# A change to a kernel

A Trainium2 kernel in raw Bass. Each change is traced through the code before it is run; then its result is given, and at the end why.

## The inputs

From the reference program:

~~~python
kernel_name = 'mk_prb_d1_jaxref_r8_3d8673'
~~~

The reference program's inputs, by name, type and shape:

~~~text
L0_attn_x: float32 [2, 1024, 256]
L0_attn_qkv_w: float32 [16, 48]
L0_attn_conv_w0: float32 [8, 1, 3, 3]
L0_attn_conv_b0: float32 [8]
L0_attn_conv_w1: float32 [8, 1, 3, 3]
L0_attn_conv_b1: float32 [8]
L0_attn_proj_w: float32 [16, 16]
L0_attn_proj_b: float32 [16]
L0_attn_ln_w: float32 [16]
L0_attn_ln_b: float32 [16]
L0_ffn_gate_weight: float32 [16, 256]
L0_ffn_e_score_correction_bias: float32 [16]
L0_ffn_gate_proj: float32 [16, 176, 256]
L0_ffn_up_proj: float32 [16, 176, 256]
L0_ffn_down_proj: float32 [16, 256, 176]
L0_ffn_shared_gate_w: float32 [352, 256]
L0_ffn_shared_up_w: float32 [352, 256]
L0_ffn_shared_down_w: float32 [256, 352]
~~~

## The kernel

This version passes the check below. Parts that the changes do not touch are left out, as marked.

~~~python
from contextlib import ExitStack
import concourse.bass as bass
from concourse import mybir
F32 = mybir.dt.float32
F32R = mybir.dt.float32r
I32 = mybir.dt.int32
ALU = mybir.AluOpType
ACT = mybir.ActivationFunctionType
AX = mybir.AxisListType
P = 128
B = 2
ROWS = 1024
H = 256
KT = H // P
T = B * ROWS
C = 16
TOK = H // C
# ... lines 18 to 20 left out
TOP = 6
# ... lines 22 to 24 left out
NBLK = 4
BT = T // NBLK
TILES = BT // P
SHARED = -(-SI // P)
UNITS = SHARED * NBLK
# ... lines 30 to 33 left out
NT = T * TOP // P + NE - 1
RT = NT + 1
KEEP = 8
REC = KT * 2 * I + 2 * H
XW = H + NE
RING = 7
LEAD = 4
LANES = 6
FLIGHT_AHEAD, FLIGHT = 2, 3
PACED = 40
YRING = 4
# ... lines 45 to 47 left out
MARKS = (5, 9, 12, 14, 15, 16)
PARTS = 7
READY = {0: MARKS[0] * TOP, MARKS[0] * TOP - NE + 1: MARKS[1] * TOP, MARKS[1] * TOP - NE + 1: TOK * TOP}
DONE = {first: min(mark * TOP + NE - 1, NT) for first, mark in zip((0,) + MARKS[1:], MARKS[1:])}
# ... lines 52 to 68 left out
XCHUNKS = ((0, 4), (4, 10), (10, 16))
# ... lines 70 to 75 left out
XN_OUT_AT = 32
FULL = T * TOP // P
PADS_AT = 2
PROJECTIONS_AT = {91 + j: (j,) for j in range(8)}
PROJECTION_WEIGHTS_AT = range(85, 89)
NORM_AT = 100
GROUPS = ((0, 3), (3, 6), (6, 9), (9, 12), (12, 14), (14, 15), (15, 16))
# ... lines 83 to 93 stand in the diff
    return sum(last - first for first, last, _ in (FETCHES[m] for m in range(n + 1) if place_of(m) == place_of(n)))
def quota_until(t):
    return min(sum(WINDOW_OPS) - AHEAD, 7 * min(t, SENT_BY) // 4 + (19 * max(t - SENT_BY, 0) + 9) // 10)
def attention_quota(t):
    return quota_until(t + 1) - quota_until(t)
def late_jobs(s):
    if s not in range(5):
# ... lines 101 to 109 left out
class Tally:
    def __init__(self):
        self.n = 0
    def add(self, k=1):
        self.n += k
    def value(self):
        return self.n
def build(nc, x, wall, wexp, consts, out):
    ctx = ExitStack()
    with ctx:
        cursor = [16512]
        def at(name, shape, dt=F32, offset=None):
            size = 4
            for n in shape[1:]:
                size *= n
            if offset is None:
                offset = cursor[0]
                cursor[0] += -(-size // 32) * 32
            return nc.alloc_sbuf_tensor_at(name, shape, dt, offset=offset)
        def sem(name):
# ... lines 130 to 136 stand in the diff
        upto_c = at("upto_c", [P, NE, TOK], F32R, prod_at + 1792 * 4)
        sc = at("sc", [P, HD * P])
        cst = at("cst", [P, CONSTS])
        ident = at("ident", [P, P])
        mask8 = at("mask8", [P, WIN])
        stats = at("stats", [P, TOK, 6])
        mv = at("mv", [P, TOK, 2])
        rstd = at("rstd", [P, TOK])
        expo = at("expo", [P, 8])
        idle = at("idle", [P, 1])
        gw = at("gw", [P, KT, 2 * NE], F32R)
        lane_f = at("lane_f", [P, 1])
        slot_i = at("slot_i", [P, KEEP * TOK], I32)
# ... lines 150 to 155 stand in the diff
        spare = at("spare", [P, WIDE * H], F32, blk_at)
        assert cursor[0] == blk_at + 4 * WIDE * H
        q_at = cursor[0]
        qkv = at("qkv", [P, 2 * B * COMBO])
        after_q, cursor[0] = cursor[0], q_at + 2 * COMBO * 4
        raw_at = cursor[0]
        raw = at("raw", [P, SHARED, WTILE])
# ... lines 163 to 165 left out
        zrow = at("zrow", [P, XW])
        assert cursor[0] <= after_q, cursor[0] - after_q
        cursor[0] = after_q
        xrow = at("xrow", [P, C * XW])
# ... lines 170 to 173 left out
        xg = at("xg", [P, RING, XW])
        assert cursor[0] <= t_at + T * 4
        cursor[0] = t_at + T * 4
        y_s = at("y_s", [P, YRING, H])
# ... lines 178 to 187 left out
        gat = at("gat", [P, FEW - 1, WIDE * H])
# ... lines 189 to 193 left out
        sil_at = cursor[0]
        sil = at("sil", [P, SILS, BT])
        in_lo = at("in_lo", [P, SILS, BT], F32R, sil_at)
        lt = at("lt", [2 * NE, LTS, 2 * P], F32, sil_at)
        both = at("both", [2 * NE, NE])
        tri = at("tri", [P, P], F32R)
        all1 = at("all1", [P, P], F32R)
# ... lines 201 to 206 stand in the diff
        guA = [ctx.enter_context(nc.psum_tensor(f"gate{i}", [P, BT], F32)) for i in range(2)]
        guB = [ctx.enter_context(nc.psum_tensor(f"up{i}", [P, BT], F32)) for i in range(2)]
        ps_y = ctx.enter_context(nc.psum_tensor("ps_y", [P, TILES * H], F32))
        misc = [ctx.enter_context(nc.psum_tensor(f"misc{i}", [P, 512], F32)) for i in range(2)]
        x_in = [sem(f"x_in{i}") for i in range(len(XCHUNKS))]
        cst_in, xn_out = sem("cst_in"), sem("xn_out")
        tail_zeros, pads_ok, pad_zeros = sem("tail_zeros"), sem("pads_ok"), sem("pad_zeros")
        xn_in, out_sp, out_act, w_in, tail_in = sem("xn_in"), sem("out_sp"), sem("out_act"), sem("w_in"), sem("tail_in")
        raw_in = [sem(f"raw_in{i}") for i in range(SHARED)]
        sent = [sem(f"sent{i}") for i in range(LANES)]
# ... lines 217 to 223 stand in the diff
        lt_ps, lt_sb, both_ok, logit_ps, sig_ok = sem("lt_ps"), sem("lt_sb"), sem("both_ok"), sem("logit_ps"), sem("sig_ok")
        qkv_ps, qkv_ok, qkv_odd = sem("qkv_ps"), sem("qkv_ok"), sem("qkv_odd")
        tables, tri_ok, sel_ok, prefix_ps, ediag_ok, erow_ps, rows_ok = (
            sem("tables"), sem("tri_ok"), sem("sel_ok"), sem("prefix_ps"), sem("ediag_ok"), sem("erow_ps"), sem("rows_ok"))
        slots_ok, weights_ok, norm_ok = sem("slots_ok"), sem("weights_ok"), sem("norm_ok")
        wsplit_hi, wsplit_lo = sem("wsplit_hi"), sem("wsplit_lo")
        g_ps, u_ps, sil_ok, m_ok, ihi_ok, ilo_ok, ilo_dve = (
            sem("g_ps"), sem("u_ps"), sem("sil_ok"), sem("m_ok"), sem("ihi_ok"), sem("ilo_ok"), sem("ilo_dve"))
        d_ok, y_ok = sem("d_ok"), sem("y_ok")
        first_ps, second_ps, xt_sb, gate_ok, mid_ok, it_sb, y_sb = (
            sem("first_ps"), sem("second_ps"), sem("xt_sb"), sem("gate_ok"), sem("mid_ok"), sem("it_sb"), sem("y_sb"))
        step, sub_ok, exp_ok, att_ok, attx_ok = sem("step"), sem("sub_ok"), sem("exp_ok"), sem("att_ok"), sem("attx_ok")
        at_ps, at_sb, z_ps, z_sb, sq_ok = sem("at_ps"), sem("at_sb"), sem("z_ps"), sem("z_sb"), sem("sq_ok")
        var_ok, dev_ok = sem("var_ok"), sem("dev_ok")
        row = cst[:, C_ROW:CONSTS]
        begins = sc[:, 0:5 * (PARTS + 1) * NE].rearrange("p (n e) -> p n e", n=5)
        seg = sc[:, HD * P - TOK * NE:]
        begins_left = sc[:, 5 * (PARTS + 1) * NE:HD * P - TOK * NE]
        xw = xrow[:, :].rearrange("p (c w) -> p c w", w=XW)
# ... lines 243 to 245 left out
        SC, VAL, PAIR, GS, GR, BEAT, EIGHT, SUM, ONE, TWO = 0, 256, 512, 896, 960, 1024, 1280, 1408, 1536, 1792
        MORE, SAME, COUNT = 512, 768, 1024
        prodf = prod[:, :, :].rearrange("p a b -> p (a b)")
        def area(a, n):
            return prodf[:, a:a + n]
        def ce(a):
            return area(a, 256).rearrange("p (c e) -> p c e", e=NE)
# ... lines 253 to 256 left out
        places = [gat[:, i, :] for i in range(FEW - 1)] + [spare[:, :], sc[:, 0:WIDE * H]] + [prod[:, i, H:H + WIDE * H] for i in range(2)]
        def bank(n):
            return (misc[1][:, :], ps_y[:, 0:2 * H], ps_y[:, 2 * H:4 * H])[n % 3]
        def normed(engine, n):
            both = sum(m in SHARED_NORMS for m in range(n + 1))
            engine.wait_ge(xn_ok, 2 * (n + 1) - both)
            if n in SHARED_NORMS:
                engine.wait_ge(xn_odd, both)
        def lt_bank(n):
            return (guA[0], guA[1], guB[0], guB[1])[n % LTS][0:2 * NE, 0:2 * P]
        def job_bank(n):
            if FIRST_JOBS <= n < EARLY_JOBS:
                return misc[1][:, :]
            if n < FIRST_JOBS:
                return (misc[1][:, :], ps_y[:, 0:2 * H], ps_y[:, 2 * H:4 * H])[n % 3]
            return (misc[1][:, :], misc[0][:, :], ps_y[:, 0:2 * H], ps_y[:, 2 * H:4 * H])[n % 4]
# ... lines 273 to 280 left out
        def landed(engine, lanes, n):
            for i, lane in enumerate(lanes):
                if len(range(i, n, LANES)):
                    engine.wait_ge(lane, 16 * len(range(i, n, LANES)))
        def zero_tiles(engine, t0, t1, done):
            engine.dma_start(xs_dram[t0 * P:t1 * P, :].rearrange("(t p) w -> p t w", p=P),
                             zrow[:, :].unsqueeze(1).to_broadcast([P, t1 - t0, XW])).then_inc(done, 16)
        def zero_pads(engine, queue, quads):
            engine.wait_ge(pads_ok, 1)
            engine.wait_ge(tail_zeros, 16)
            regs = [engine.alloc_register(f"pad_at{quads[0]}_{i}") for i in range(4)]
            for e in quads:
                queue.load(regs, pad_row[0:1, e:e + 4])
                for reg in regs:
                    row0 = queue.snap(reg, min_val=0, max_val=NT * P)
                    engine.dma_start(xs_dram[bass.ds(row0, P), :], zrow[:, :]).then_inc(pad_zeros, 16)
        def zeros_left(engine):
            engine.wait_ge(tail_zeros, 16)
            engine.wait_ge(pad_zeros, 16 * NE)
        def load_x(engine, n, b_of):
            c0, c1 = XCHUNKS[n]
            for run, b, r in lane_runs():
                if b == b_of:
                    engine.dma_start(yacc[run, c0 * H:c1 * H].rearrange("p (c w) -> p c w", w=H),
                                     x[b].rearrange("(c r) w -> r c w", c=C)[r, c0:c1, :]).then_inc(x_in[n], 16)
# ... lines 306 to 312 stand in the diff
                                     yacc[run, c0 * H:c1 * H].rearrange("p (c w) -> p c w", w=H)).then_inc(done, 16)
        block = ctx.enter_context(nc.Block())
        @block.sync
        def _(sp):
            for n in range(len(XCHUNKS)):
                load_x(sp, n, 0)
                if n == 1:
                    sp.dma_start(cst[:, :], consts).then_inc(cst_in, 16)
            for m in range(SHARED):
                sp.dma_start(raw[:, m, :], wall[m]).then_inc(raw_in[m], 16)
            sp.wait_ge(zeros, 1)
            zero_tiles(sp, FULL, NT + 1, tail_zeros)
            for e in range(TAIL):
                sp.dma_start(wrec[:, e * REC:(e + 1) * REC], wexp[:, e * REC:(e + 1) * REC]).then_inc(w_in, 16)
            zero_pads(sp, nc.sync, range(0, NE // 2, 4))
            sp.wait_ge(d_ok, UNITS)
# ... lines 329 to 334 stand in the diff
            def load_tile(t):
                if t in READY:
                    landed(sp, sent, READY[t])
                if t >= RING:
                    sp.wait_ge(mid_ok, t - RING + 1)
# ... lines 340 to 346 stand in the diff
                if t + LEAD < NT:
                    load_tile(t + LEAD)
                if t >= 3:
                    store_tile(t - 3)
                if t - XN_OUT_AT in range(2 * 4):
                    run, b, r = lane_runs()[t - XN_OUT_AT]
                    sp.dma_start(by_lane(xn_dram, b, r), xw[run, :, 0:H]).then_inc(xn_out, 16)
                if XN_AT <= t < XN_AT + 2 * 4:
                    sp.wait_ge(attx_ok, 16)
                    sp.wait_ge(xn_out, 16 * 8)
                    run, b, r = lane_runs()[t - XN_AT]
                    sp.dma_start(xn2[run, :], xn_dram[ROWS * b:ROWS * (b + 1), :].rearrange("(k m) w -> k (m w)", m=TOK)[r]
                                 ).then_inc(xn_in, 16)
            for i in range(len(OUT_CHUNKS)):
                store_out(sp, i, 0, out_sp)
            sp.wait_ge(out_sp, 16 * 4 * len(OUT_CHUNKS))
            for i in range(YRING):
                sp.wait_ge(put[i], 16 * len(range(i, NT, YRING)))
        @block.gpsimd
        def _(pool):
            nc.gpsimd.memset(ident[:, :], 0.0).then_inc(gen, 1)
            nc.gpsimd.memset(mask8[:, :], 1.0).then_inc(gen, 1)
            nc.gpsimd.memset(expo[:, :], -0.5).then_inc(gen, 1)
            nc.gpsimd.memset(zrow[:, :], 0.0).then_inc(zeros, 1)
            pool.wait_ge(gen, 3)
            nc.gpsimd.affine_select(out=ident[:, :], in_=ident[:, :], compare_op=ALU.not_equal, fill=1.0, base=0,
# ... lines 373 to 378 left out
            def power(q):
                c0, c1 = XCHUNKS[q]
                pool.wait_ge(stat, q + 1)
                nc.gpsimd.tensor_tensor(rstd[:, c0:c1], mv[:, c0:c1, 1], expo[:, 0:c1 - c0], ALU.pow).then_inc(rstd_ok, 1)
                pool.wait_ge(rstd_ok, q + 1)
                nc.gpsimd.tensor_tensor(mv[:, c0:c1, 0], mv[:, c0:c1, 0], rstd[:, c0:c1], ALU.mult).then_inc(shift_ok, 1)
# ... lines 385 to 414 left out
            for n in range(TOK * TOP):
                c, k = divmod(n, TOP)
                if n % (4 * TOP) == 0:
                    pool.wait_ge(slots_ok, c // 4 + 1)
                landed_one = n - (FLIGHT_AHEAD if n < PACED else FLIGHT)
                if landed_one >= 0:
                    pool.wait_ge(sent[landed_one % LANES], 16 * (landed_one // LANES + 1))
                if (n - PACED) * 3 // 5 > 0:
                    pool.wait_ge(mid_ok, (n - PACED) * 3 // 5)
                o = c * KEEP + k
                nc.gpsimd.indirect_dma_start(xs_dram[0:DONE[max(d for d in DONE if d <= c)] * P, :],
                                             bass.IndirectOffsetOnAxis(slot_i[:, o:o + 1], 0), xw[:, c, :], None
                                             ).then_inc(sent[n % LANES], 16)
# ... lines 428 to 445 stand in the diff
                act.wait_ge(raw_in[m], 16)
                nc.scalar.activation(w_hi[:, m, :], raw[:, m, :], ACT.Copy).then_inc(wsplit_hi, 1)
            def norm(n):
                act.wait_ge(shift_ok, [q for q in range(len(XCHUNKS)) if XCHUNKS[q][0] <= 2 * n][-1] + 1)
                for c in (2 * n,) if n in SHARED_NORMS else (2 * n, 2 * n + 1):
                    nc.scalar.activation(xw[:, c, 0:H], yacc[:, c * H:(c + 1) * H], ACT.Identity, bias=mv[:, c, 0:1],
# ... lines 452 to 501 left out
            nc.scalar.activation(area(SC, 256), misc[0][:, 0:TOK * NE], ACT.Sigmoid).then_inc(sig_ok, 1)
            for u in range(UNITS):
                first, second, last = late_jobs(u - 2)
                silu(u)
                for n in range(FIRST_JOBS) if u == 1 else first:
# ... lines 507 to 516 left out
            act.wait_ge(rows_ok, 2)
# ... lines 518 to 535 left out
            def result(t):
                if t + 2 in EXP_AT and t:
                    act.wait_ge(y_sb, t)
                act.wait_ge(second_ps, rounds(t, 3))
                if t >= YRING:
                    act.wait_ge(put[t % YRING], 16 * (t // YRING))
                elif t == 0:
                    act.wait_ge(qkv_ps, QKV_JOBS)
                nc.scalar.activation(y_s[:, t % YRING, :], ps_y[:, t % 2 * 2 * H:t % 2 * 2 * H + H], ACT.Copy).then_inc(y_sb, 1)
            def late_step(t):
                for b, piece in ATTX_AT.get(t, ()):
                    bt, br = divmod(b, 2)
                    if (b, piece) == (0, 0):
                        act.wait_ge(xn_out, 16 * 8)
                        landed(act, sent, TOK * TOP)
# ... lines 551 to 559 left out
                for j in TRANSPOSES_AT.get(t, ()):
                    bt, i = divmod(j, WIN)
                    act.wait_ge(at_ps, j + 1)
                    for l in range(2):
                        src = misc[j % 2][:, 0:2 * P].rearrange("p (h c a l) -> p l h c a", h=2, a=4, l=2)[:, l]
# ... lines 565 to 571 left out
                for j in PROJECTIONS_AT.get(t, ()):
                    act.wait_ge(z_ps, j + 1)
                    nc.scalar.activation(xrow[:, j * 512:(j + 1) * 512], misc[j % 2][:, :], ACT.Square).then_inc(sq_ok, 1)
# ... lines 575 to 578 left out
            for t in range(NT + 3):
                if t < NT:
                    gate(t)
                if 2 <= t < NT + 2 and t - 1 not in EXP_AT:
# ... lines 583 to 585 left out
                else:
                    if t >= 3:
                        result(t - 3)
                    if t + 2 < NT:
# ... lines 590 to 595 left out
        def _(pe):
            pe.wait_ge(masks, 1)
            for _ in range(WARM_UP):
                nc.tensor.matmul(guA[0][:, 0:P], ident[:, :], ident[:, :], start=True, stop=True)
            def transposes(n):
# ... lines 601 to 603 left out
                for i in range(2):
                    for k in range(KT):
                        o = (i * KT + k) * P
                        last = nc.tensor.transpose(bank(n)[:, o:o + P], xw[:, 2 * n + i, k * P:(k + 1) * P], ident[:, :])
# ... lines 608 to 618 left out
            def logits_back(n):
# ... lines 620 to 622 left out
                for i in range(2):
                    c = 2 * n + i
                    last = nc.tensor.matmul(misc[0][:, c * NE:(c + 1) * NE], lt[:, n % LTS, i * P:(i + 1) * P], both[:, :],
                                            start=True, stop=True, skip_group_check=True)
                last.then_inc(logit_ps, 1)
            def qkv_job(n):
                bt, i, jh = job(n)
                if n == 0:
                    pe.wait_ge(blk_ok, 1)
                    pe.wait_ge(lo_ok, VISITS)
                if n < FIRST_JOBS:
                    before = n - 3
                elif n < EARLY_JOBS:
                    before = n - 1 if n > FIRST_JOBS else FIRST_JOBS - 3
                else:
# ... lines 638 to 643 stand in the diff
                    if on_vector(before):
                        pe.wait_ge(qkv_odd, (before - EARLY_JOBS) // 4 + 1)
                    else:
                        pe.wait_ge(qkv_ok, before + 1 - max(before + 1 - EARLY_JOBS, 0) // 4)
                for q, (xs, ws) in enumerate(((xT_hi, blk_hi), (xT_lo, blk_hi), (xT_hi, blk_lo))):
                    last = nc.tensor.matmul(job_bank(n)[:, 0:3 * C * WIN], xs[:, jh, 2 * i + bt:T:16], ws[:, :], start=(q == 0), stop=(q == 2))
                last.then_inc(qkv_ps, 1)
            def prefix():
                pe.wait_ge(tri_ok, 1)
                wide = TOK * NE
                pe.wait_ge(sel_ok, 1)
                nc.tensor.matmul(misc[0][:, 0:wide], tri[:, :], selm[:, :], start=True, stop=False, skip_group_check=True)
                pe.wait_ge(sel_ok, 2)
                nc.tensor.matmul(misc[0][:, NE:wide].rearrange("p (c e) -> p c e", e=NE), all1[:, :],
                                 upto_c[:, :, 0:TOK - 1].rearrange("p e c -> p c e"), start=False, stop=True, skip_group_check=True)
                for n, mark in enumerate(MARKS):
                    last = nc.tensor.matmul(misc[0][:, wide + n * NE:wide + (n + 1) * NE], all1[:, :], upto_c[:, :, mark - 1],
                                            start=True, stop=True, skip_group_check=True)
                last.then_inc(prefix_ps, 1)
            def expert_rows():
# ... lines 664 to 669 stand in the diff
                    pe.wait_ge(m_ok, u - 1)
                else:
                    pe.wait_ge(lt_sb, VISITS)
                pe.wait_ge(lo_ok, VISITS if b else 2)
                pe.wait_ge(wsplit_lo, tile + 1)
                for a, (ps, done) in enumerate(((guA[u % 2], g_ps), (guB[u % 2], u_ps))):
                    for k in range(KT):
# ... lines 677 to 683 left out
            def down(u):
                tile, b = u % SHARED, u // SHARED
                first, final = tile == 0, tile == SHARED - 1
                if first and b:
                    pe.wait_ge(y_ok, b)
# ... lines 689 to 695 left out
                for t in range(TILES):
                    for q, (xs, ws) in enumerate(((in_hi[:, u % 2, :], w_hi), (in_hi[:, u % 2, :], w_lo), (in_lo[:, u % SILS, :], w_hi))):
                        last = nc.tensor.matmul(ps_y[:, t * H:(t + 1) * H], xs[:, t * P:(t + 1) * P],
                                                ws[:, tile, UP:WTILE], start=(first and q == 0 and t % 2 == 0),
                                                stop=(final and q == 2), skip_group_check=True)
                last.then_inc(d_ok, 1)
            for n in range(VISITS):
                transposes(n)
                if n == 1:
                    for _ in range(KEEP_WARM):
                        nc.tensor.matmul(guB[1][:, 0:P], ident[:, :], ident[:, :], start=True, stop=True)
# ... lines 707 to 719 left out
            prefix()
            for s in range(UNITS):
                if s + 2 < UNITS:
                    gate_up(s + 2, s)
                down(s)
                for n in late_jobs(s)[2]:
# ... lines 726 to 731 stand in the diff
                    pe.wait_ge(xt_sb, t - 1)
                for k in range(KT):
                    last = nc.tensor.transpose(guB[t % 2][:, k * P:(k + 1) * P], xg[:, t % RING, k * P:(k + 1) * P], ident[:, :])
                return last
            def gate_up_tile(t, record):
                pe.wait_ge(xt_sb, t + 1)
# ... lines 738 to 743 left out
            def middle(t):
                pe.wait_ge(mid_ok, t + 1)
                if t >= 2:
                    pe.wait_ge(y_sb, t - 1)
                elif t == 0:
                    pe.wait_ge(qkv_ok, QKV_JOBS - EARLY_JOBS // 4)
                    pe.wait_ge(qkv_odd, EARLY_JOBS // 4)
                for k in range(2):
                    o = t % 2 * 2 * H + H + k * P
                    last = nc.tensor.transpose(ps_y[0:HALF, o:o + P], inter_s[:, t % 2, k * HALF:(k + 1) * HALF], ident[:, :])
# ... lines 754 to 760 left out
            def transpose_attention(j):
# ... lines 762 to 765 left out
                for h in range(2):
                    a0 = bt * 2048 + i * 256 + h * P
                    last = nc.tensor.transpose(misc[j % 2][:, h * P:(h + 1) * P], xrow[:, a0:a0 + P], ident[:, :])
                last.then_inc(at_ps, 1)
            def project(j):
# ... lines 771 to 775 left out
                nc.tensor.matmul(misc[j % 2][:, :], ones[:, :], prow[:, :].unsqueeze(1).to_broadcast([2, 4, P]),
                                 start=True, stop=False, skip_group_check=True)
                for c in range(4):
                    last = nc.tensor.matmul(misc[j % 2][:, c * P:(c + 1) * P], attT[:, 2 * j + c // 2, c % 2], pblk[:, :],
                                            start=False, stop=True, skip_group_check=True)
                last.then_inc(z_ps, 1)
            pe.wait_ge(rows_ok, 2)
            sets = [[pe.alloc_register(f"w_of{s}_{i}") for i in range(4)] for s in range(2)]
# ... lines 784 to 791 left out
            for t in range(NT + 3):
                if t < NT:
                    if t % 4 == 0:
                        group = sets[t // 4 % 2]
                        nc.tensor.load(group, w_row[0:1, t:t + 4])
                        for i in range(4):
                            held[t + i] = nc.tensor.snap(group[i], min_val=0, max_val=(NE - 1) * REC)
                    last = gate_up_tile(t, held[t])
                if 2 <= t <= NT + 1:
                    last = middle(t - 2)
                if t <= NT + 1:
# ... lines 803 to 805 left out
                if t + 2 < NT:
                    last = columns(t + 2)
                last.then_inc(second_ps, 1)
                for j in TRANSPOSES_AT.get(t, ()):
                    transpose_attention(j)
                for j in PROJECTIONS_AT.get(t, ()):
                    project(j)
        @block.vector
        def _(dve):
            mine = Tally()
            def do(ins):
                ins.then_inc(step, 1)
                mine.add()
            def settle(but=0):
                dve.wait_ge(step, mine.value() - but)
# ... lines 821 to 823 left out
            def norms(q):
                c0, c1 = XCHUNKS[q]
                dve.wait_ge(x_in[q], 16 * 8)
                for j in range(c0, c1):
                    do(nc.vector.bn_stats(stats[:, j, :], yacc[:, j * H:(j + 1) * H]))
                settle()
                for j in range(c0, c1):
                    do(nc.vector.bn_aggr(mv[:, j, :], stats[:, j, :]))
                settle()
                do(nc.vector.tensor_scalar(mv[:, c0:c1, 0], mv[:, c0:c1, 0], -1.0, None, ALU.mult))
                nc.vector.tensor_scalar_add(mv[:, c0:c1, 1], mv[:, c0:c1, 1], LN_EPS).then_inc(stat, 1)
# ... lines 835 to 841 left out
            def norm(n):
                dve.wait_ge(shift_ok, [q for q in range(len(XCHUNKS)) if XCHUNKS[q][0] <= 2 * n][-1] + 1)
                c = 2 * n + 1
                nc.vector.tensor_scalar(xw[:, c, 0:H], yacc[:, c * H:(c + 1) * H], rstd[:, c:c + 1], mv[:, c, 0:1], ALU.mult, ALU.add
                                        ).then_inc(xn_odd, 1)
            def sum_of_both():
                dve.wait_ge(masks, 1)
                nc.vector.tensor_tensor(both[:, :], ident[0:2 * NE, 0:NE], ident[0:2 * NE, NE:2 * NE], ALU.add).then_inc(both_ok, 1)
# ... lines 850 to 855 left out
            def qkv_weights():
                dve.wait_ge(masks, 2)
                blk = area(PAIR, 3 * C * WIN)
# ... lines 859 to 865 left out
            def projection_weights():
                for a, part in enumerate((cst[:, C_PROJ:C_PROJ + C], row[:, R_PB:R_PB + C])):
                    mean = stats[:, 0, a:a + 1]
                    settle()
                    do(nc.vector.tensor_reduce(mean, part, AX.X, ALU.add))
# ... lines 871 to 878 left out
                do(nc.vector.tensor_scalar(ones[:, :], ident[0:2, :], 0.0, 1.0, ALU.mult, ALU.add))
# ... lines 880 to 884 left out
                do(nc.vector.tensor_scalar(hi_row, prow[:, 0:C].bitcast(F32), ident[0:2, 0:1], None, ALU.mult))
                settle()
                do(nc.vector.tensor_scalar(lo_row, lo_row, ident[0:2, 1:2], None, ALU.mult))
# ... lines 888 to 895 left out
            def ranks(values, n, dst):
                beats = area(BEAT, TOK * n * n).rearrange("p (c e f) -> p c e f", c=TOK, e=n)
                for e in range(n):
                    mine_e = values[:, :, e:e + 1]
                    if e:
                        do(nc.vector.tensor_tensor(beats[:, :, e, 0:e], values[:, :, 0:e],
                                                   mine_e.to_broadcast([P, TOK, e]), ALU.is_ge))
                    else:
                        settle()
                    do(nc.vector.tensor_tensor(beats[:, :, e, e:n], values[:, :, e:n],
                                               mine_e.to_broadcast([P, TOK, n - e]), ALU.is_gt))
                    yield
                settle()
                do(nc.vector.tensor_reduce(dst, beats, AX.X, ALU.add))
                yield
            def eights(values):
                settle()
                for c in range(TOK):
                    do(nc.vector.max(area(EIGHT + c * KEEP, KEEP), values[:, c, :]))
                    if c % 4 == 3:
                        yield
            def routing():
                dve.wait_ge(tri_ok, 1)
                dve.wait_ge(sig_ok, 1)
                do(nc.vector.tensor_tensor(ce(VAL), ce(SC), row[:, R_BIAS:R_BIAS + NE].unsqueeze(1).to_broadcast([P, TOK, NE]),
                                           ALU.add))
                yield
                v = area(VAL, 256).rearrange("p (n f) -> p n f", f=4)
                pr = area(PAIR, 384).rearrange("p (n s) -> p n s", s=6)
# ... lines 925 to 930 left out
                do(nc.vector.tensor_reduce(area(GS, 64), pr, AX.X, ALU.max))
                yield
                gr = area(GR, 64)
                for _ in ranks(area(GS, 64).rearrange("p (c g) -> p c g", g=4), 4, gr.rearrange("p (c g) -> p c g", g=4)):
# ... lines 935 to 940 left out
                for _ in eights(ce(VAL)):
                    yield
                sixth = area(EIGHT, KEEP * TOK).rearrange("p (c k) -> p c k", k=KEEP)[:, :, TOP - 1:TOP].to_broadcast([P, TOK, NE])
# ... lines 944 to 948 left out
                do(nc.vector.tensor_reduce(area(SUM, TOK), ce(MORE), AX.X, ALU.add))
                do(nc.vector.tensor_tensor_scan(area(COUNT, 256), seg[:, :], area(SAME, 256), 0.0, ALU.mult, ALU.add))
                yield
                tt(ce(COUNT), ce(COUNT), area(SUM, TOK).unsqueeze(2).to_broadcast([P, TOK, NE]), ALU.add)
                settle()
                do(nc.vector.scalar_tensor_tensor(area(SAME, 256), area(COUNT, 256), TOP + 0.5, area(SAME, 256), ALU.is_lt, ALU.mult))
                yield
                settle()
                nc.vector.tensor_tensor(selm[:, 0:TOK * NE], area(MORE, 256), area(SAME, 256), ALU.add).then_inc(sel_ok, 1)
                yield
                chosen = selm[:, 0:TOK * NE].bitcast(F32)
                total, comb = area(SUM, TOK), ce(ONE)
                dve.wait_ge(sel_ok, 1)
                by_expert = area(COUNT, 256)
                do(nc.vector.tensor_tensor(by_expert.rearrange("p (e c) -> p c e", c=TOK), ce(MORE), ce(SAME), ALU.add))
# ... lines 964 to 969 left out
                do(nc.vector.tensor_reduce(total, comb, AX.X, ALU.add))
# ... lines 971 to 975 left out
                nc.vector.scalar_tensor_tensor(xw[:, :, H:XW], comb, 2.5, total.unsqueeze(2).to_broadcast([P, TOK, NE]), ALU.mult,
                                               ALU.mult).then_inc(weights_ok, 1)
                yield
                counts = misc[0][:, TOK * NE:(TOK + len(MARKS)) * NE]
# ... lines 980 to 985 left out
                do(nc.vector.tensor_scalar(whole[:, :], whole[:, :], 7, None, ALU.logical_shift_right))
# ... lines 987 to 998 left out
                do(nc.vector.tensor_scalar(tiles[:, NE:PARTS * NE], upto[:, NE:PARTS * NE], float(P), None, ALU.mult))
                settle(1)
                do(nc.vector.tensor_scalar(shift[:, NE:2 * NE], shift[:, NE:2 * NE], float(P), 1.0, ALU.mult, ALU.add))
                settle()
                do(nc.vector.tensor_scalar(work[:, later], work[:, later], float(P), None, ALU.mult))
# ... lines 1004 to 1009 left out
                do(nc.vector.tensor_scalar(base, upto[0:1, PARTS * NE:], 1.0, float(P), ALU.max, ALU.mult))
                tt(inner, inner, work[0:1, later], ALU.mult)
                settle()
                do(nc.vector.tensor_reduce(end, inner.rearrange("p (n e) -> p e n", e=NE), AX.X, ALU.add))
# ... lines 1014 to 1018 left out
                def every(ap, n):
                    return ap[:, n * NE:(n + 1) * NE].unsqueeze(1).to_broadcast([P, TOK, NE])
                dve.wait_ge(weights_ok, 1)
                pos = misc[0][:, 0:TOK * NE].rearrange("p (c e) -> p c e", e=NE)
# ... lines 1023 to 1046 left out
                tt(area(TWO, 256), area(TWO, 256), chosen, ALU.mult)
                yield
                settle()
                for c in range(TOK):
                    do(nc.vector.max(area(EIGHT + c * KEEP, KEEP), ce(TWO)[:, c, :]))
                    if c % 4 == 3:
                        some = slice((c - 3) * KEEP, (c + 1) * KEEP)
                        settle()
# ... lines 1055 to 1060 stand in the diff
                do(nc.vector.tensor_reduce(one, tiles[:, every_part], AX.X, ALU.add))
                settle()
                do(nc.vector.tensor_scalar(whole[:, 0:1], one, -1.0, None, ALU.add))
                settle()
                do(nc.vector.tensor_scalar(whole[:, 1:2], whole[:, 0:1], NE - 1, None, ALU.bitwise_and))
                settle()
                do(nc.vector.tensor_copy(one, whole[:, 1:2]))
                settle()
                nc.vector.tensor_scalar(ediag[:, :], ident[:, :], one, None, ALU.mult).then_inc(ediag_ok, 1)
                yield
            def tile_experts():
                dve.wait_ge(weights_ok, 1)
# ... lines 1073 to 1078 stand in the diff
                nc.vector.tensor_tensor(sil[:, u % SILS, :], guB[u % 2][:, :], sil[:, u % SILS, :], ALU.mult).then_inc(m_ok, 1)
            def lo(u):
                dve.wait_ge(ihi_ok, u + 1)
                nc.vector.tensor_tensor(in_lo[:, u % SILS, :], sil[:, u % SILS, :], in_hi[:, u % 2, :].bitcast(F32), ALU.subtract
                                        ).then_inc(ilo_dve, 1)
            def y_sum(b):
                dve.wait_ge(d_ok, SHARED * (b + 1))
                for j in range(TILES):
                    c = TILES * b + j
                    acc = yacc[:, c * H:(c + 1) * H]
                    last = nc.vector.scalar_tensor_tensor(acc, ps_y[:, j * H:(j + 1) * H], row[:, R_LNB + c:R_LNB + c + 1], acc,
                                                          ALU.add, ALU.add)
                    if j + 1 < TILES:
                        do(last)
                last.then_inc(y_ok, 1)
# ... lines 1094 to 1115 left out
            def attention():
                kwq = "p (k w q) -> p k w q"
                for b in range(2 * B):
# ... lines 1119 to 1147 left out
                    do(nc.vector.tensor_reduce(tm, st, AX.X, ALU.max))
# ... lines 1149 to 1165 left out
                    do(nc.vector.tensor_reduce(rs, st, AX.X, ALU.add))
# ... lines 1167 to 1172 left out
                    def value(n, but):
                        pk = sk[:, n].rearrange("p (w q) -> p w q", q=WIN)
                        vk = vv.rearrange("p (d w k) -> p k d w", d=HD, k=WIN)[:, n]
                        tt(prod[:, n % 2, :].rearrange("p (d w q) -> p d w q", d=HD, q=WIN),
                           pk.unsqueeze(1).to_broadcast([P, HD, 16, WIN]), vk.unsqueeze(3).to_broadcast([P, HD, 16, WIN]),
                           ALU.mult, but)
                    for n in range(0, WIN, 2):
                        value(n, 1 if n else 0)
                        yield
                        value(n + 1, 1)
# ... lines 1183 to 1205 left out
            def tile_result(t):
                if t:
                    dve.wait_ge(y_sb, t)
                dve.wait_ge(second_ps, rounds(t, 3))
                if t >= YRING:
                    dve.wait_ge(put[t % YRING], 16 * (t // YRING))
                nc.vector.tensor_copy(y_s[:, t % YRING, :], ps_y[:, t % 2 * 2 * H:t % 2 * 2 * H + H]).then_inc(y_sb, 1)
# ... lines 1213 to 1215 left out
            def projected(j):
                dve.wait_ge(sq_ok, j + 1)
                nc.vector.tensor_tensor(Zt[:, 32 * j:32 * j + 32, :], misc[j % 2][:, :].rearrange("p (t c) -> p t c", c=C),
                                        row[:, R_LNW:R_LNW + C].unsqueeze(1).to_broadcast([P, 32, C]), ALU.mult).then_inc(z_sb, 1)
                do(nc.vector.tensor_reduce(var[:, 32 * j:32 * j + 32],
                                           xrow[:, j * 512:(j + 1) * 512].rearrange("p (t c) -> p t c", c=C), AX.X, ALU.add))
            def normalise():
# ... lines 1223 to 1238 left out
                for b in range(NBLK):
                    some = slice(TILES * b, TILES * b + TILES)
                    part = Zt[:, :, some]
                    acc = yacc[:, b * 1024:(b + 1) * 1024].rearrange("p (c t) -> p c t", c=TILES)
                    tt(part, part, dev.unsqueeze(2).to_broadcast([P, 2 * P, TILES]), ALU.mult)
                    yield
# ... lines 1245 to 1250 stand in the diff
                    yield
            sums, parts = Tally(), Tally()
            def add_results(n):
                first, last, _ = FETCHES[n]
                acc = yacc[:, first * H:last * H]
                dve.wait_ge(got[place_of(n)], 16 * fetched(n))
                if sums.value():
                    dve.wait_ge(added, sums.value())
                if parts.value():
                    dve.wait_ge(norm_ok, parts.value())
                nc.vector.tensor_tensor(acc, acc, places[place_of(n)][:, 0:(last - first) * H], ALU.add).then_inc(added, 1)
                sums.add()
            route = routing()
            heads = attention()
            for u in range(-1, UNITS):
                if u >= 0:
                    mult(u)
                for _ in range(ROUTE_PLAN.get(u, 0)):
                    next(route, None)
                if u > LO_POOL:
                    lo(u - 1)
                if u == UNITS - 1:
                    lo(u)
                if u >= SHARED + 1 and (u - 1) % SHARED == 0:
                    y_sum(u // SHARED - 1)
# ... lines 1276 to 1284 stand in the diff
                next(heads)
            assert AHEAD == sum(HEADS_PLAN.values()) + EARLY_JOBS // 4
            dve.wait_ge(qkv_ps, QKV_JOBS)
            late = normalise()
            weights = projection_weights()
            sets = [[dve.alloc_register(f"weight_of{s}_{i}") for i in range(4)] for s in range(2)]
            dve.wait_ge(rows_ok, 2)
            for t in range(NT):
                if t % 4 == 0:
                    group = sets[t // 4 % 2]
                    nc.vector.load(group, e_row[0:1, t:t + 4])
                    held = [nc.vector.snap(r, min_val=H, max_val=H + NE - 1) for r in group]
# ... lines 1297 to 1300 left out
                    if t >= 3:
                        tile_result(t - 3)
                    tile_columns(t + 2)
                for _ in range(attention_quota(t)):
                    next(heads)
                if t in PROJECTION_WEIGHTS_AT:
# ... lines 1307 to 1321 stand in the diff
    import numpy as np
    import concourse.bacc as bacc
    from concourse.bass_utils import run_bass_kernel_spmd as run
    a = {k: np.asarray(v) for k, v in inputs.items()}
    def tiles_up(w):
        w = np.concatenate([w, np.zeros((-len(w) % P, H), w.dtype)])
# ... lines 1328 to 1350 left out
    args = [nc.dram_tensor(k, v.shape, mybir.dt.from_np(v.dtype), kind="ExternalInput").ap() for k, v in arrays.items()]
    o = nc.dram_tensor("out", (B, ROWS, H), F32, kind="ExternalOutput").ap()
# ... lines 1353 to 1355 left out
~~~

## The check

Each version is built for the chip and then run in the instruction-level simulator with its race detector on. The run must end, and the outputs must be finite and agree with the reference within bounds. A version can fail by a data race, a semaphore race, a deadlock, NaN or inf, wrong values, a read of memory that it has not written, or a refusal by the build. The simulator fills memory that was never written with NaN and refuses most reads of bytes that still belong to an earlier tile.

## Change 1, to the kernel above

~~~diff
--- before.py
+++ after.py
@@ -83,11 +83,11 @@
 WIDE = 3
 FETCHES = tuple((first, last, k) for first, last in GROUPS for k in range(TOP))
 FEW, PLACES = 4, 7
-ADD_AT = {}
-for _n in range(24):
-    ADD_AT.setdefault(76 + 14 * _n // 9, []).append(_n)
+COUNTED = 4
+OWN = COUNTED * TOP
+TOPS_AT, COUNTS_AT = 8, 10
 def place_of(n):
-    return n % FEW if n < 2 * FEW else n % PLACES
+    return n % FEW if n < OWN else n % PLACES
 def before_at(n):
     return next((m for m in range(n - 1, -1, -1) if place_of(m) == place_of(n)), None)
 def fetched(n):
@@ -130,7 +130,6 @@
             return ctx.enter_context(nc.semaphore(name))
         xn_dram = nc.dram_tensor("xn_dram", [T, H], F32).ap()
         xs_dram = nc.dram_tensor("xs_dram", [(NT + 1) * P, XW], F32).ap()
-        y_dram = nc.dram_tensor("y_dram", [NT * P, H], F32).ap()
         yacc = at("yacc", [P, TOK * H])
         prod_at = cursor[0]
         prod = at("prod", [P, 2, HD * P])
@@ -150,6 +149,7 @@
         w_row = at("w_row", [1, RT], I32)
         e_row = at("e_row", [1, RT], I32)
         pad_row = at("pad_row", [1, NE], I32)
+        done_row = at("done_row", [1, COUNTED], I32)
         blk_at = cursor[0]
         blk_hi = at("blk_hi", [P, 3 * C * WIN], F32R)
         blk_lo = at("blk_lo", [P, 3 * C * WIN], F32R)
@@ -201,6 +201,10 @@
         selm = at("selm", [P, TOK * NE], F32R)
         ediag = at("ediag", [P, P], F32R)
         whole = at("whole", [P, (len(MARKS) + 1) * NE], I32)
+        tops = at("tops", [P, TOK])
+        top = at("top", [TOK, 1])
+        last_f = at("last_f", [1, TOK])
+        last_i = at("last_i", [1, COUNTED], I32)
         assert cursor[0] <= after_w, cursor[0] - after_w
         cursor[0] = after_w
         assert cursor[0] <= 229344, cursor[0]
@@ -217,7 +221,9 @@
         xg_in = [sem(f"xg_in{i}") for i in range(RING)]
         put = [sem(f"put{i}") for i in range(YRING)]
         got = [sem(f"got{i}") for i in range(PLACES)]
-        added = sem("added")
+        added, pool_added = sem("added"), sem("pool_added")
+        rows_at = sem("rows_at")
+        tops_ok, tops_ps, top_ok, last_ps, done_ok = sem("tops_ok"), sem("tops_ps"), sem("top_ok"), sem("last_ps"), sem("done_ok")
         masks, zeros, gen, stat = sem("masks"), sem("zeros"), sem("gen"), sem("stat")
         rstd_ok, shift_ok, xn_ok, xn_odd = sem("rstd_ok"), sem("shift_ok"), sem("xn_ok"), sem("xn_odd")
         proj_ok, gw_ok, blk_ok, tp, hi_ok, lo_ok = sem("proj_ok"), sem("gw_ok"), sem("blk_ok"), sem("tp"), sem("hi_ok"), sem("lo_ok")
@@ -306,7 +312,9 @@
         def store_out(engine, i, b, done):
             c0, c1 = OUT_CHUNKS[i]
             engine.wait_ge(norm_ok, (c1 - 1) // TILES + 1)
-            engine.wait_ge(added, TOP * sum(first < c1 for first, _ in GROUPS))
+            engine.wait_ge(pool_added, min(OWN, TOP * sum(first < c1 for first, _ in GROUPS)))
+            if TOP * sum(first < c1 for first, _ in GROUPS) > OWN:
+                engine.wait_ge(added, TOP * sum(first < c1 for first, _ in GROUPS) - OWN)
             for run, b_of, r in lane_runs():
                 if b_of == b:
                     engine.dma_start(out[b].rearrange("(c r) w -> r c w", c=C)[r, c0:c1, :],
@@ -329,6 +337,7 @@
             sp.wait_ge(erow_ps, 1)
             sp.wait_ge(rows_ok, 2)
             sp.wait_ge(weights_ok, 1)
+            sp.wait_ge(done_ok, 1)
             sp.wait_ge(m_ok, UNITS)
             sp.dma_start(wrec[:, TAIL * REC:], wexp[:, TAIL * REC:]).then_inc(tail_in, 16)
             sp.wait_ge(qkv_ps, QKV_JOBS - WIN)
@@ -340,7 +349,7 @@
                 sp.dma_start(xg[:, t % RING, :], xs_dram[t * P:(t + 1) * P, :]).then_inc(xg_in[t % RING], 16)
             def store_tile(t):
                 sp.wait_ge(y_sb, t + 1)
-                sp.dma_start(y_dram[t * P:(t + 1) * P, :], y_s[:, t % YRING, :]).then_inc(put[t % YRING], 16)
+                sp.dma_start(xs_dram[t * P:(t + 1) * P, 0:H], y_s[:, t % YRING, :]).then_inc(put[t % YRING], 16)
             for t in range(LEAD):
                 load_tile(t)
             for t in range(NT + 3):
@@ -428,18 +437,38 @@
             def stored(c):
                 for i in range(YRING):
                     pool.wait_ge(put[i], 16 * len(range(i, DONE[c], YRING)))
+            def own_sum(n):
+                first, last, _ = FETCHES[n]
+                acc = yacc[:, first * H:last * H]
+                pool.wait_ge(got[place_of(n)], 16 * fetched(n))
+                if n:
+                    pool.wait_ge(pool_added, n)
+                nc.gpsimd.tensor_tensor(acc, acc, places[place_of(n)][:, 0:(last - first) * H], ALU.add).then_inc(pool_added, 1)
+            landed(pool, sent, TOK * TOP)
+            nc.gpsimd.tensor_scalar(slot_i[:, :], slot_i[:, :], float(XW), None, ALU.mult).then_inc(rows_at, 1)
+            pool.wait_ge(rows_at, 1)
+            pool.wait_ge(y_ok, NBLK)
+            pool.wait_ge(done_ok, 1)
+            counted = [nc.gpsimd.value_load(done_row[0:1, g:g + 1], min_val=YRING + 1, max_val=NT) for g in range(COUNTED)]
             for n, (first, last, k) in enumerate(FETCHES):
-                if k == 0 and first in DONE:
+                if k == 0 and n < OWN:
+                    pool.wait_ge(y_sb, counted[n // TOP])
+                    nc.gpsimd.tensor_tensor(expo[:, 0:1], expo[:, 1:2], expo[:, 2:3], ALU.mult)
+                elif k == 0 and first in DONE:
                     stored(first)
-                if before_at(n) is not None:
-                    pool.wait_ge(added, before_at(n) + 1)
+                if before_at(n) is not None and before_at(n) < OWN:
+                    pool.wait_ge(pool_added, before_at(n) + 1)
+                elif before_at(n) is not None:
+                    pool.wait_ge(added, before_at(n) + 1 - OWN)
                 elif n >= FEW:
                     pool.wait_ge(att_ok, 2 * B)
                 for c in range(first, last):
                     o, there = c * KEEP + k, (c - first) * H
                     nc.gpsimd.indirect_dma_start(places[place_of(n)][:, there:there + H], None,
-                                                 y_dram[0:DONE[max(d for d in DONE if d <= first)] * P, :],
+                                                 xs_dram[0:DONE[max(d for d in DONE if d <= first)] * P, :].rearrange("r (w o) -> (r w) o", o=1),
                                                  bass.IndirectOffsetOnAxis(slot_i[:, o:o + 1], 0)).then_inc(got[place_of(n)], 16)
+                if 1 <= n <= OWN:
+                    own_sum(n - 1)
         @block.scalar
         def _(act):
             def split_hi(m):
@@ -638,6 +667,7 @@
                     before = n - 4 if n >= EARLY_JOBS + 4 else EARLY_JOBS - 1
                 if n == EARLY_JOBS + 1:
                     pe.wait_ge(rows_ok, 2)
+                    pe.wait_ge(done_ok, 1)
                 if n == EARLY_JOBS + 2:
                     pe.wait_ge(y_ok, NBLK)
                 if before >= 0:
@@ -664,6 +694,14 @@
                 pe.wait_ge(ediag_ok, 1)
                 nc.tensor.matmul(misc[0][:, 384:512], all1[:, :], ediag[:, :], start=True, stop=True,
                                  skip_group_check=True).then_inc(erow_ps, 1)
+            def column_tops():
+                pe.wait_ge(tops_ok, 1)
+                pe.wait_ge(rows_ok, 2)
+                nc.tensor.transpose(misc[0][0:TOK, 0:P], tops[:, :], ident[:, :]).then_inc(tops_ps, 1)
+            def tops_in_row():
+                pe.wait_ge(top_ok, 1)
+                nc.tensor.matmul(misc[0][0:1, P:P + TOK], top[:, :], ident[0:TOK, 0:TOK], start=True, stop=True,
+                                 skip_group_check=True).then_inc(last_ps, 1)
             def gate_up(u, between):
                 tile, b = u % SHARED, u // SHARED
                 if u >= 2:
@@ -726,6 +764,10 @@
                     qkv_job(n)
                 if s == ROWS_AT:
                     expert_rows()
+                if s == TOPS_AT:
+                    column_tops()
+                if s == COUNTS_AT:
+                    tops_in_row()
             def columns(t):
                 pe.wait_ge(xg_in[t % RING], 16 * (t // RING + 1))
                 if t >= 2:
@@ -1055,6 +1097,8 @@
                         nc.vector.tensor_scalar(slot_i[:, some], area(EIGHT + some.start, 4 * KEEP), -1.0, None, ALU.add
                                                 ).then_inc(slots_ok, 1)
                         yield
+                settle()
+                nc.vector.tensor_copy(tops[:, :], area(EIGHT, TOK * KEEP).rearrange("p (c k) -> p c k", k=KEEP)[:, :, 0]).then_inc(tops_ok, 1)
                 one = work[:, 0:1]
                 do(nc.vector.tensor_scalar(tiles[:, every_part], begin[:, every_part], lane_f[:, 0:1], None, ALU.is_le))
                 settle()
@@ -1073,6 +1117,19 @@
                 dve.wait_ge(erow_ps, 1)
                 nc.vector.tensor_scalar(w_row[:, :], misc[0][0:1, 384:384 + RT], float(REC), None, ALU.mult).then_inc(rows_ok, 1)
                 nc.vector.tensor_scalar(e_row[:, :], misc[0][0:1, 384:384 + RT], float(H), None, ALU.add).then_inc(rows_ok, 1)
+            def column_max():
+                dve.wait_ge(tops_ps, 1)
+                nc.vector.tensor_reduce(top[:, :], misc[0][0:TOK, 0:P], AX.X, ALU.max).then_inc(top_ok, 1)
+            def tiles_done():
+                dve.wait_ge(last_ps, 1)
+                groups = last_f[0:1, 0:COUNTED]
+                do(nc.vector.tensor_reduce(groups, misc[0][0:1, P:P + COUNTED * WIDE].rearrange("p (g c) -> p g c", c=WIDE), AX.X, ALU.max))
+                settle()
+                do(nc.vector.tensor_scalar(last_i[:, :], groups, P - 1.0, None, ALU.add))
+                settle()
+                do(nc.vector.tensor_scalar(last_i[:, :], last_i[:, :], 7, None, ALU.logical_shift_right))
+                settle()
+                nc.vector.tensor_scalar(done_row[:, :], last_i[:, :], float(YRING), None, ALU.add).then_inc(done_ok, 1)
             def mult(u):
                 dve.wait_ge(u_ps, u + 1)
                 dve.wait_ge(sil_ok, u + 1)
@@ -1245,6 +1302,7 @@
                     tt(part, part, xt[:, :, some], ALU.add)
                     yield
                     settle()
+                    dve.wait_ge(pool_added, min(OWN, TOP * sum(first < (b + 1) * TILES for first, _ in GROUPS)))
                     dve.wait_ge(added, sums.value())
                     nc.vector.tensor_tensor(acc, acc, part.rearrange("p t c -> p c t"), ALU.add).then_inc(norm_ok, 1)
                     parts.add()
@@ -1276,9 +1334,12 @@
                 if u == ROWS_AT + 2:
                     assert next(route, None) is None
                     tile_experts()
+                if u == TOPS_AT + 2:
+                    column_max()
                 for _ in range(HEADS_PLAN.get(u, 0)):
                     next(heads)
             y_sum(NBLK - 1)
+            tiles_done()
             zeros_left(dve)
             for i in range(EARLY_JOBS // 4):
                 qkv_store(EARLY_JOBS + 4 * i + 3)
@@ -1307,15 +1368,13 @@
                     next(weights, None)
                 for j in PROJECTIONS_AT.get(t - 1, ()):
                     projected(j)
-                for n in ADD_AT.get(t, ()):
-                    add_results(n)
                 if t >= NORM_AT:
                     next(late)
             assert next(heads, None) is None
             for i, _ in enumerate(late):
                 if i % 2:
-                    add_results(sums.value())
-            for n in range(sums.value(), len(FETCHES)):
+                    add_results(OWN + sums.value())
+            for n in range(OWN + sums.value(), len(FETCHES)):
                 add_results(n)
 EXP_AT = {next(t for t in range(1, NT) if quota_until(t - 1) >= sum(WINDOW_OPS[:b]) + 17 - AHEAD): b for b in range(2 * B)}
 def kernel(**inputs):
~~~

### Trace

1. Hunks in order.
- Constants: `ADD_AT` goes; `COUNTED = 4`, `OWN = 24`, `TOPS_AT`, `COUNTS_AT` arrive; `place_of` switches from mod 4 to mod 7 at 24 instead of 8.
- `y_dram` goes.
- SBUF gains `done_row`, `tops`, `top`, `last_f`, `last_i`.
- Semaphores gain `pool_added`, `rows_at`, `tops_ok`, `tops_ps`, `top_ok`, `last_ps`, `done_ok`.
- `store_out` waits on `pool_added`, and on `added` less OWN.
- SP waits on `done_ok`; `store_tile` writes `xs_dram` columns 0:H.
- Pool: `own_sum`, scaled `slot_i`, register waits on `y_sb`, new reuse waits, gathers from a flat view of `xs_dram`.
- PE: `done_ok` wait in `qkv_job`; `column_tops` and `tops_in_row` in `misc[0]`.
- DVE: `tops` copy, `column_max`, `tiles_done`, a `pool_added` wait in `normalise`, and `add_results` from index 24 only.

2. Sizes. XW = 256 + 16 = 272 and NT = 2048*6/128 + 15 = 111. FETCHES has 7*6 = 42 entries. Entries 0..23 cover groups (0,3), (3,6), (6,9), (9,12); entry 24 is group (12,14), k = 0.

3. Is storing y into `xs_dram` safe against the tile's load? `store_tile(t)` waits `y_sb >= t + 1`; result t depends on the matmuls over `xg`, and `columns` waits `xg_in`. So the load of tile t has landed first. Later scatters into tile t are excluded by the `READY` wait in `load_tile`: for t = 0 it needs 30 scatters, for t = 15 it needs 54, for t = 39 all 96. Closed.

4. Does the scaled index fit? `slot_i * 272` is at most about 111*128*272 = 3,864,576, below 2^24, so the fp32 path is exact. `landed(pool, sent, TOK * TOP)` precedes the in-place scaling, and `pool.wait_ge(rows_at, 1)` follows it. The flat view has one element per row, with a destination of H elements per partition. How the builder takes the length is not printed; nothing printed speaks against H contiguous words.

5. Does the tile count justify the gather? `tops` takes the largest `EIGHT` entry, which is slot + 1, because `slot_i` is that value minus 1. Then (top + 127) >> 7 is the tile count N, and `done_row` = N + 4. `y_sb >= N + 4` means results 0..N+3 are out. Result t waits `put[t % 4] >= 16*(t//4)`, so store t-4 has landed, which covers tiles 0..N-1. For group (9,12), DONE is 12*6+15 = 87, so the register is at most 91, within `max_val=NT`. Sound.

6. The dummy `tensor_tensor(expo[:, 0:1], expo[:, 1:2], expo[:, 2:3])`: `expo` was set by `memset`, and its operands are SBUF, legal on Pool. Between two dummies stand `own_sum` calls that wait on `pool_added`; the earlier readers in `power` are waited for through `rstd_ok`. No hazard is visible.

7. The DVE/PE exchange in `misc[0]`. `tops[:, :]` is written with `tops_ok`; PE waits for that and `rows_ok` 2, so the 384.. columns have been read. It transposes [128,16] into `misc[0][0:16, 0:128]`. `column_max` waits `tops_ps` and writes `top` [16,1]. PE at s = 10 waits `top_ok`, then writes `misc[0][0:1, 128:144]`. DVE at u = 10 runs `mult(10)` before `column_max`, and PE issued gate-up 10 at s = 8, so there is no circle there. The next user of the bank, job EARLY_JOBS + 1, waits `done_ok`. The place of that job is in left-out lines.

8. The three-operation chain in `tiles_done` has `settle()` between steps, and `last_f` is written for columns 0:4 only, as read. The 12 columns p (g c) with c = 3 match groups 0..3.

9. Yacc ordering. `normalise` block 0 covers columns 0..3 and waits min(24, 12) = 12; block 1 waits 18; block 2 waits 24; block 3 waits 24. `add_results` starts at index 24, columns 12 upward, never touching Pool's columns 0..11. Pool waits `y_ok` NBLK first. A wait on `added` with value 0 is trivially met.

10. Pool's loop by hand, as the place reuse waits changed.
- n = 0: fetch into place 0; no sum, since 1 <= n fails.
- n = 1: fetch into place 1, then `own_sum(0)`: waits `got[0]`, `pool_added` becomes 1.
- n = 4: place 0, `before_at` = 0, waits `pool_added >= 1`. Issued so far are own_sum(0..2), giving 3. Met.
- n = 12: place 0, `before_at` = 8, needs 9; sums 0..10 give 11. Met.
- n = 23: place 3, `before_at` = 19, needs 20; sums 0..21 give 22. Met. Then `own_sum(22)` makes 23.

11. The switch at n = 24. `place_of(24)` = 24 % 7 = 3. `before_at(24)` searches m = 23 downward: `place_of(23)` = 23 % 4 = 3, a match at once. As 23 < OWN, the branch is `pool.wait_ge(pool_added, before_at(n) + 1)`, that is `pool_added >= 24`.
Who makes the 24th increment? Only `own_sum(23)`, called by `if 1 <= n <= OWN: own_sum(n - 1)` at the bottom of trip n = 24, after this wait on the same Pool queue. The count stands at 23. `pool_added` appears in no other `then_inc`.

12. Could another engine supply it? The diff shows increments of `pool_added` only in `own_sum`, and the name did not exist before the change. So Pool stops for ever at trip 24. DVE then cannot pass block 2 of `normalise` (`pool_added` 24) or fetch 24's `got`, and `store_out` also needs 24 for its later chunks. The values are fixed at build time, so no schedule avoids it.

13. Before trip 24 could anything else fail? `stored(12)` is met once tiles 0..86 are stored, which does not depend on Pool. Space in the `after_w` region cannot be totalled from the printed lines; growth is small. The race questions above all closed.

14. Weighing: the self-wait at n = 24 is certain on every schedule. The flat gather view and the space are possible but unsupported suspicions. The forecast is a hang, with Pool waiting for its own later `own_sum(23)`.

Verdict before the run: it deadlocks (chance of passing: 3 in 100).

### Result

The version deadlocked.

~~~text
DeadlockException: Deadlock detected!
simulate(): machine quiescent with 5 timeline(s) still parked — deadlock:
  Core 0: PL waits for an instruction of its own.
  Core 0: PL is stuck at I-1585 (RegisterMove, just before kernel.py:467): pool_added (Sem141) is 23 and must be >= 24. PL I-1592 (TensorTensor, kernel.py:446) would add 1, but comes 5 instructions after this wait, on the same engine.
  Core 0: PE is stuck at I-10361 (EventSemaphore, just after kernel.py:800): barrier_Pool_Activation_PE_DVE_SP_release (Sem97) is 0 and must be >= 1. PL I-10368 (EventSemaphore) would add 4, but comes 57 instructions after I-1585, where PL is stuck.
  Core 0: SP is stuck at I-708 (EventSemaphore, just before kernel.py:320): norm_ok (Sem179) is 2 and must be >= 3. DVE I-10273 (TensorTensor, kernel.py:1307) would add 1, but comes 1 instruction after I-10272, where DVE is stuck; 1 more instruction would add to it.
  Core 0: DVE is stuck at I-10272 (EventSemaphore, just before kernel.py:1307): pool_added (Sem141) is 23 and must be >= 24. PL I-1592 (TensorTensor, kernel.py:446) would add 1, but comes 5 instructions after I-1585, where PL is stuck.
  Core 0: ACT is stuck at I-3193 (EventSemaphore, just before kernel.py:320): norm_ok (Sem179) is 2 and must be >= 3. DVE I-10273 (TensorTensor, kernel.py:1307) would add 1, but comes 1 instruction after I-10272, where DVE is stuck; 1 more instruction would add to it.
~~~

## Trying a fix

Step 11 found it: PL waits for `pool_added` 24 while it holds 23, and the `TensorTensor` that would add 1 is `own_sum(23)`, later on the same queue. A repair must issue that sum before trip 24 waits, keeping the other gathers ahead of their sums.

~~~diff
--- before.py
+++ after.py
@@ -452,4 +452,6 @@
             counted = [nc.gpsimd.value_load(done_row[0:1, g:g + 1], min_val=YRING + 1, max_val=NT) for g in range(COUNTED)]
             for n, (first, last, k) in enumerate(FETCHES):
+                if n == OWN:
+                    own_sum(n - 1)
                 if k == 0 and n < OWN:
                     pool.wait_ge(y_sb, counted[n // TOP])
@@ -468,5 +470,5 @@
                                                  xs_dram[0:DONE[max(d for d in DONE if d <= first)] * P, :].rearrange("r (w o) -> (r w) o", o=1),
                                                  bass.IndirectOffsetOnAxis(slot_i[:, o:o + 1], 0)).then_inc(got[place_of(n)], 16)
-                if 1 <= n <= OWN:
+                if 1 <= n < OWN:
                     own_sum(n - 1)
         @block.scalar
~~~

Sum 23 now needs only `got[3]` from trip 23 and `pool_added` 23, both supplied earlier, so the reuse wait for 24 can pass, as can DVE's and the stores'. Each sum is still issued once, and no count or space changes. The remaining risk is what the stop hid: the gathers from entry 24 on, the last DVE sums, and the numerical result of the flat gather view. The printed waits for those close. Chance of passing: 82 in 100.

The patched version passed the check.

The run confirms that sum 23 at the top of trip 24 lets Pool pass, and that nothing the stop hid fails the check; the patched version was not run on a chip. It cures the fault, giving up only that sum's lag behind gather 24. "A repair must issue that sum before trip 24 waits" is too strong: `place_of` could give fetch 24 another place, which was not run. "The printed waits for those close" reaches too far for the numerical result of the flat gather view: waits alone do not settle it, and the passed check does so only in the simulator.

## Why change 1 failed

An engine cannot pass a wait whose only missing increment follows on its own queue. The rule comes from the code and the message. Before the change the sums ran on the Vector engine, so Pool's reuse wait on `added` was fed from another queue.

A chip would likely hang too (not run); the Trainium skill's page "Debugging Trainium Hangs" lists unsatisfiable semaphore waits as a cause.

The trace in hindsight. The forecast was right. Step 11 decided it, on the count that step 10 prepared. Step 12's reach to DVE block 2 is confirmed too.

Step 13 is false in "met once tiles 0..86 are stored": `DONE[12]` is 14*6+15 = 99, so `stored(12)` needs tiles 0..98. Its "does not depend on Pool" is too wide as well: `load_tile` waits for Pool's scatters through `sent`. Those scatters precede the fetch loop on Pool's queue, so the conclusion that `stored(12)` can be met stands.

Step 8 miscounts the chain in `tiles_done`: the code has four operations, with a `settle()` between each two. Its finding is unchanged.

Step 7 left the place of job EARLY_JOBS + 1 to left-out lines, and step 4 left the flat gather's length open. The patched version keeps both, so the checker accepts them there; how the chip treats them is not run.

To carry over. When a queue waits for a count that only the same queue raises, check that the increments the wait needs stand above it. Where a consumer lags its producer in that queue and the rule that assigns buffer places changes at a boundary, run the boundary trip by hand.
